# Self-attention setup: the relative-distance iota per quadrant, its completion tickets, and the shared list of partition slices

A Trainium2 kernel in raw Bass, reviewed for correctness before it was run.

## The reference

~~~python
import numpy as np
import jax
import jax.numpy as jnp
def _softmax(x, axis=-1):
    return jax.nn.softmax(x, axis=axis)
def _gelu(x):
    return jax.nn.gelu(x, approximate=True)
def _silu(x):
    return jax.nn.silu(x)
def _sigmoid(x):
    return jax.nn.sigmoid(x)
def _layernorm(x, axis=-1, eps=1e-05):
    m = jnp.mean(x, axis=axis, keepdims=True)
    v = jnp.var(x, axis=axis, keepdims=True)
    return (x - m) / jnp.sqrt(v + eps)
def _scatter_add(tgt, idx, src, axis=0):
    return tgt.at[idx].add(src)
def _segment_sum(src, seg, n):
    return jax.ops.segment_sum(src, seg, n)
kernel_name = 'mk_perceiver_d1_seqx_r2_0a805f'
def setup_inputs(seed: int=0):
    np.random.seed(seed)
    _w = jnp.asarray
    def _rec_inputs():
        import jax
        import jax.numpy as jnp
        _rk = jax.random.key(seed)
        x = 7.22e-05 + 1 * jax.random.normal(jax.random.fold_in(_rk, 1), (64, 32, 512), jnp.float32)
        _lenS = 32 - jax.random.randint(jax.random.fold_in(_rk, 7), (64,), 0, max(1, 32 // 4) + 1, jnp.int32)
        _lenS2 = 257 - jax.random.randint(jax.random.fold_in(_rk, 8), (64,), 0, max(1, 257 // 4) + 1, jnp.int32)
        _ctx_768P = jax.random.normal(jax.random.fold_in(_rk, 11), (64, 16, 384), jnp.float32)
        _ctx_768c = jax.random.dirichlet(jax.random.fold_in(_rk, 511), 0.3 * jnp.ones((16,), jnp.float32), (64, 257))
        _ctx_768t = jnp.einsum('bsk,bkd->bsd', _ctx_768c, _ctx_768P)
        _ctx_768t = _ctx_768t * jax.lax.rsqrt(jnp.mean(jnp.square(_ctx_768t)) + 1e-12) * 0.953939
        ctx_768 = -0.000191848 + 0.999787 * (_ctx_768t + 0.3 * jax.random.normal(jax.random.fold_in(_rk, 611), (64, 257, 384), jnp.float32))
        return (x, ctx_768)
    x, ctx_768 = _rec_inputs()
    def _L0_xattn_setup():
        import jax, jax.numpy as jnp
        import numpy as np
        HEADS = 16
        DIM_HEAD = 64
        QUERY_DIM = 512
        CONTEXT_DIM = 384
        INNER = HEADS * DIM_HEAD
        SCALE = DIM_HEAD ** (-0.5)
        key = jax.random.key(seed)
        ks = jax.random.split(key, 7)
        B, Sq, Skv = (4, 1024, 1024)
        x = jax.random.normal(ks[0], (B, Sq, QUERY_DIM), dtype=jnp.float32)
        context = jax.random.normal(ks[1], (B, Skv, CONTEXT_DIM), dtype=jnp.float32)
        w_q = jax.random.normal(ks[2], (QUERY_DIM, INNER), dtype=jnp.float32) / np.sqrt(QUERY_DIM)
        w_k = jax.random.normal(ks[3], (CONTEXT_DIM, INNER), dtype=jnp.float32) / np.sqrt(CONTEXT_DIM)
        w_v = jax.random.normal(ks[4], (CONTEXT_DIM, INNER), dtype=jnp.float32) / np.sqrt(CONTEXT_DIM)
        w_o = jax.random.normal(ks[5], (INNER, QUERY_DIM), dtype=jnp.float32) / np.sqrt(INNER)
        b_o = jax.random.normal(ks[6], (QUERY_DIM,), dtype=jnp.float32) * 0.02
        return {'x': x, 'context': context, 'w_q': w_q, 'w_k': w_k, 'w_v': w_v, 'w_o': w_o, 'b_o': b_o}
    _L0_xattn_all = _L0_xattn_setup()
    _L0_xattn_in = {k: v for k, v in _L0_xattn_all.items() if k in ('w_q', 'w_k', 'w_v', 'w_o', 'b_o')}
    del _L0_xattn_all
    def _L0_attn_setup():
        import jax, jax.numpy as jnp
        import numpy as np
        N_HEAD = 16
        NEG_INF = jnp.finfo(jnp.float32).min
        key = jax.random.key(seed)
        k1, k2, k3, k4 = jax.random.split(key, 4)
        B, T, C = (4, 1024, 512)
        x = jax.random.normal(k1, (B, T, C), dtype=jnp.float32)
        w_attn = jax.random.normal(k2, (C, 3 * C), dtype=jnp.float32) * C ** (-0.5)
        w_proj = jax.random.normal(k3, (C, C), dtype=jnp.float32) * C ** (-0.5)
        decay_raw = jax.random.normal(k4, (N_HEAD,), dtype=jnp.float32)
        return {'x': x, 'w_attn': w_attn, 'w_proj': w_proj, 'decay_raw': decay_raw}
    _L0_attn_all = _L0_attn_setup()
    _L0_attn_in = {k: v for k, v in _L0_attn_all.items() if k in ('w_attn', 'w_proj', 'decay_raw')}
    del _L0_attn_all
    def _L0_ffn_setup():
        import jax, jax.numpy as jnp
        import numpy as np
        MANT_BITS = 8
        _PWL_X = jnp.linspace(-4.0, 4.0, 33, dtype=jnp.float32)
        _PWL_Y = 0.5 * _PWL_X * (1.0 + jax.lax.erf(_PWL_X / jnp.sqrt(jnp.float32(2.0))))
        def float2fix(x, mantissa_bits):
            s = jnp.float32(2.0 ** mantissa_bits)
            q = jnp.round(x * s) / s
            return x + jax.lax.stop_gradient(q - x)
        def pwlin_gelu_basic(x, mantissa_bits_in, mantissa_bits_out):
            xq = float2fix(x, mantissa_bits_in)
            y = jnp.interp(xq, _PWL_X, _PWL_Y)
            y = jnp.where(xq > 4.0, xq, jnp.where(xq < -4.0, jnp.float32(0.0), y))
            return float2fix(y, mantissa_bits_out)
        key = jax.random.key(seed)
        k_x, k_w1, k_b1, k_w2, k_b2 = jax.random.split(key, 5)
        dim, ff_dim = (512, 2048)
        B, S = (32, 256)
        sc1 = 1.0 / np.sqrt(dim)
        sc2 = 1.0 / np.sqrt(ff_dim)
        return {'x': jax.random.normal(k_x, (B, S, dim), dtype=jnp.float32), 'w1': jax.random.uniform(k_w1, (dim, ff_dim), jnp.float32, -sc1, sc1), 'b1': jax.random.uniform(k_b1, (ff_dim,), jnp.float32, -sc1, sc1), 'w2': jax.random.uniform(k_w2, (ff_dim, dim), jnp.float32, -sc2, sc2), 'b2': jax.random.uniform(k_b2, (dim,), jnp.float32, -sc2, sc2)}
    _L0_ffn_all = _L0_ffn_setup()
    _L0_ffn_in = {k: v for k, v in _L0_ffn_all.items() if k in ('w1', 'b1', 'w2', 'b2')}
    del _L0_ffn_all
    return {'x': x, 'ctx_768': ctx_768, 'L0_xattn_w_q': _L0_xattn_in['w_q'], 'L0_xattn_w_k': _L0_xattn_in['w_k'], 'L0_xattn_w_v': _L0_xattn_in['w_v'], 'L0_xattn_w_o': _L0_xattn_in['w_o'], 'L0_xattn_b_o': _L0_xattn_in['b_o'], 'L0_attn_w_attn': _L0_attn_in['w_attn'], 'L0_attn_w_proj': _L0_attn_in['w_proj'], 'L0_attn_decay_raw': _L0_attn_in['decay_raw'], 'L0_ffn_w1': _L0_ffn_in['w1'], 'L0_ffn_b1': _L0_ffn_in['b1'], 'L0_ffn_w2': _L0_ffn_in['w2'], 'L0_ffn_b2': _L0_ffn_in['b2']}
def reference(x, ctx_768, L0_xattn_w_q, L0_xattn_w_k, L0_xattn_w_v, L0_xattn_w_o, L0_xattn_b_o, L0_attn_w_attn, L0_attn_w_proj, L0_attn_decay_raw, L0_ffn_w1, L0_ffn_b1, L0_ffn_w2, L0_ffn_b2):
    import jax
    import jax.numpy as jnp
    def _L0_xattn_ref(x, context, w_q, w_k, w_v, w_o, b_o):
        import jax, jax.numpy as jnp
        import numpy as np
        HEADS = 16
        DIM_HEAD = 64
        QUERY_DIM = 512
        CONTEXT_DIM = 384
        INNER = HEADS * DIM_HEAD
        SCALE = DIM_HEAD ** (-0.5)
        B, Sq, _ = x.shape
        Skv = context.shape[1]
        q = (x @ w_q).reshape(B, Sq, HEADS, DIM_HEAD).transpose(0, 2, 1, 3)
        k = (context @ w_k).reshape(B, Skv, HEADS, DIM_HEAD).transpose(0, 2, 1, 3)
        v = (context @ w_v).reshape(B, Skv, HEADS, DIM_HEAD).transpose(0, 2, 1, 3)
        sim = jnp.einsum('bhid,bhjd->bhij', q, k) * SCALE
        attn = jax.nn.softmax(sim, axis=-1)
        out = jnp.einsum('bhij,bhjd->bhid', attn, v)
        out = out.transpose(0, 2, 1, 3).reshape(B, Sq, INNER)
        return out @ w_o + b_o
    def _L0_attn_ref(x, w_attn, w_proj, decay_raw):
        import jax, jax.numpy as jnp
        import numpy as np
        N_HEAD = 16
        NEG_INF = jnp.finfo(jnp.float32).min
        B, T, C = x.shape
        H = N_HEAD
        D = C // H
        qkv = x @ w_attn
        q, k, v = jnp.split(qkv, 3, axis=-1)
        q = q.reshape(B, T, H, D).transpose(0, 2, 1, 3)
        k = k.reshape(B, T, H, D).transpose(0, 2, 1, 3)
        v = v.reshape(B, T, H, D).transpose(0, 2, 1, 3)
        idx = jnp.arange(T)
        causal = jnp.where(idx[None, :] > idx[:, None], NEG_INF, 0.0).astype(jnp.float32)
        decay = jax.nn.softplus(decay_raw)
        dist = jnp.maximum(idx[:, None] - idx[None, :], 0).astype(jnp.float32)
        log1p_dist = jnp.log1p(dist)
        logw = -jnp.log1p(decay[:, None, None] * log1p_dist)
        attn_mask = causal[None, :, :] + logw
        scores = jnp.einsum('bhqd,bhkd->bhqk', q, k) * (1.0 / jnp.sqrt(jnp.float32(D)))
        scores = scores + attn_mask[None]
        att = jax.nn.softmax(scores, axis=-1)
        y = jnp.einsum('bhqk,bhkd->bhqd', att, v)
        y = y.transpose(0, 2, 1, 3).reshape(B, T, C)
        return y @ w_proj
    def _L0_ffn_ref(x, w1, b1, w2, b2):
        import jax, jax.numpy as jnp
        import numpy as np
        MANT_BITS = 8
        _PWL_X = jnp.linspace(-4.0, 4.0, 33, dtype=jnp.float32)
        _PWL_Y = 0.5 * _PWL_X * (1.0 + jax.lax.erf(_PWL_X / jnp.sqrt(jnp.float32(2.0))))
        def float2fix(x, mantissa_bits):
            s = jnp.float32(2.0 ** mantissa_bits)
            q = jnp.round(x * s) / s
            return x + jax.lax.stop_gradient(q - x)
        def pwlin_gelu_basic(x, mantissa_bits_in, mantissa_bits_out):
            xq = float2fix(x, mantissa_bits_in)
            y = jnp.interp(xq, _PWL_X, _PWL_Y)
            y = jnp.where(xq > 4.0, xq, jnp.where(xq < -4.0, jnp.float32(0.0), y))
            return float2fix(y, mantissa_bits_out)
        h = jnp.einsum('bsd,df->bsf', x, w1) + b1
        h = float2fix(h, MANT_BITS)
        h = pwlin_gelu_basic(h, MANT_BITS, MANT_BITS)
        h = float2fix(h, MANT_BITS)
        out = jnp.einsum('bsf,fd->bsd', h, w2) + b2
        return float2fix(out, MANT_BITS)
    x = x + _L0_xattn_ref(_layernorm(x, axis=-1), ctx_768, L0_xattn_w_q, L0_xattn_w_k, L0_xattn_w_v, L0_xattn_w_o, L0_xattn_b_o)
    x = x + _L0_attn_ref(_layernorm(x, axis=-1), L0_attn_w_attn, L0_attn_w_proj, L0_attn_decay_raw)
    x = x + _L0_ffn_ref(_layernorm(x, axis=-1), L0_ffn_w1, L0_ffn_b1, L0_ffn_w2, L0_ffn_b2)
    return x
_drawn_inputs = setup_inputs
def setup_inputs(seed=0):
    import zlib
    import numpy as np
    out = dict(_drawn_inputs(seed))
    spreads = {}
    factors = {'L0_ffn_b1': 7.993, 'L0_ffn_b2': 5.894}
    for name, (base, spread) in spreads.items():
        noise = np.random.default_rng([zlib.crc32(name.encode()), seed]).standard_normal(out[name].shape)
        drawn = base * np.exp(spread * noise) if base else spread * noise
        out[name] = jnp.asarray(drawn.astype(out[name].dtype))
    for name, factor in factors.items():
        out[name] = (out[name] * factor).astype(out[name].dtype)
    return out
~~~

## The kernel before

This version passed the check below.

Parts that the change does not touch are left out, as marked.

~~~python
from contextlib import ExitStack
import concourse.bass as bass
from concourse import mybir
F32 = mybir.dt.float32
F32R = mybir.dt.float32r
F16 = mybir.dt.float16
BF16 = mybir.dt.bfloat16
ALU = mybir.AluOpType
ACT = mybir.ActivationFunctionType
AX = mybir.AxisListType.X
P = 128
BANK = 512
QUAD = 32
HI, LO = 0, 1
COLUMNS_PER_US = 2400.0
EPS = 1e-5
ROUND = 1.5 * 2.0 ** 23
MASKED = -3.4028234663852886e38
B, T, C = 64, 32, 512
S, CC = 257, 384
HX, DX = 16, 64
HS, DS = 16, 32
F = 2048
ROWS = B * T
INNER = HX * DX
# ... lines 26 to 28 left out
class Step:
    def __init__(self, engine, order, parts, behind, ticket, us, lasts):
        self.engine, self.order, self.parts, self.ticket = engine, order, parts, ticket
        self.behind = {t for t in [*parts, *behind] if isinstance(t, Ticket)}
        self.us, self.lasts = us, lasts
class Engine:
# ... lines 35 to 61 left out
    def play(self, e):
        seen, last = {}, None
        for parts in self.queue:
            if self.one_by_one and last is not None:
                parts = [last, *parts]
            most = {}
            for p in parts:
                if isinstance(p, Ticket):
                    most[id(p.sem)] = max(most.get(id(p.sem), 0), p.value)
            for p in parts:
                if isinstance(p, Ticket):
                    value = most[id(p.sem)]
# ... lines 74 to 93 left out
class Phase:
# ... lines 95 to 102 left out
    def sem(self, name):
        self.n += 1
        return self.stack.enter_context(self.nc.semaphore(f"{self.name}_{name}_{self.n}"))
    def channel(self, name):
        return Channel(self, name)
    def sb(self, name, shape, dt=F32):
        return self.stack.enter_context(self.nc.sbuf_tensor(f"{self.name}_{name}", shape, dt))
    def banks(self, name, n):
        t = self.stack.enter_context(
            self.nc.psum_tensor(f"{self.name}_bank_{name}", [P, n, BANK], F32))
# ... lines 113 to 120 left out
    def settle(self):
# ... lines 122 to 134 left out
        for _ in self.steps:
# ... lines 136 to 139 left out
            free[engine] = start + s.us
            engine.queue.append(s.parts)
            for heir in heirs.get(s, []):
                ready[heir] = max(ready[heir], start + s.lasts + signal)
                missing[heir] -= 1
                if not missing[heir]:
                    waiting[heir.engine].append((ready[heir], heir))
            inc = s.parts[-1][2]
            s.ticket.value = values[s.ticket.sem] = values.get(s.ticket.sem, 0) + inc
    def __exit__(self, *error):
# ... lines 150 to 192 left out
def identity(ph):
# ... lines 194 to 196 left out
    t = ph.pool.do(lambda e: e.affine_select(
        out=ident[:], in_=ident[:], compare_op=ALU.not_equal, fill=1.0, base=0,
        pattern=[[-1, P]], channel_multiplier=1))
    return ident, t
class LayerNorm:
# ... lines 202 to 259 left out
def cross_weights(ph, w_k, w_v, wk, wv, raw, ident, ident_ready, banks):
    KC = CC // P
    SCALE = DX ** -0.5
# ... lines 263 to 289 left out
def queries(nc, x_rows, w_q, w_k, w_v, wk, wv, q_dram):
    G = 512
    with Phase(nc, "p1") as ph:
        ident, ident_ready = identity(ph)
        xs = ph.slots("x", 4, [P, C], dma=True)
        zts = ph.slots("zt", 2, [P, 2, C // P, G], F32R)
        qs = ph.slots("q", 3, [P, G], dma=True)
        norm = LayerNorm(ph, ident, ident_ready, ph.banks("turn", 2))
        outs = ph.banks("out", 4)
# ... lines 299 to 308 left out
        for r in range(tiles):
            normalise(0, r)
        raw = ph.slots("raw", 2, [P, INNER], dma=True)
        wq, wq_ready = load_weight(ph, "wq", w_q, (KT, INNER), raw)
        n = 0
# ... lines 314 to 335 left out
def cross_attention(nc, ctx_dram, wk, wv, q_dram, o_dram):
    GB = 8
    GR = GB * T
    KC = CC // P
    SP = S // P
    assert S == SP * P + 1
    HT = P // T
    NT = HX // HT
    SW = S + 1
    assert DX == 64
    STACK = 2 * QUAD + 1
    with Phase(nc, "p2") as ph:
        pe, act, dve, pool, sp = ph.pe, ph.act, ph.dve, ph.pool, ph.sp
        ident, ident_ready = identity(ph)
        qo = ph.sb("qo", [P, 2, KC, GB, HX, T], F32R)
        q_in = ph.slots("q_in", 4, [P, GR], dma=True)
        ctx_in = ph.slots("ctx_in", 2, [P, SP, CC], dma=True)
        odd_in = ph.slots("odd_in", 2, [STACK, CC], dma=True)
        ctx = ph.slots("ctx", 2, [P, 2, SP, CC], F32R)
        odd = ph.slots("odd", 2, [STACK, CC], F32R)
        ctxt = ph.slots("ctxt", 2, [P, 2, KC, SW], F32R)
        PW = SP * P + STACK
# ... lines 358 to 360 left out
        oddp = ph.slots("oddp", 2, [STACK, 2 * P], F32R)
        o_out = ph.slots("o_out", 2, [DX, GR], dma=True)
        small = ph.slots("small", 4, [P, 4])
        b_score = ph.banks("score", 3)
# ... lines 365 to 376 left out
        def load_context(b):
# ... lines 378 to 383 left out
            for s in range(3):
                o.ready += [sp.load(o.channel, lambda e, s=s: e.dma_start(
                    o.tile[s * QUAD:s * QUAD + 1, :], ctx_dram[b, SP * P:S, :]))]
        def split_context(b):
            c, o = ctx_in[b % 2], odd_in[b % 2]
# ... lines 389 to 396 left out
            lo = pool.do(lambda e: e.tensor_tensor(
                w.tile[2 * QUAD:STACK, :], o.tile[2 * QUAD:STACK, :],
                f32(w.tile[2 * QUAD:STACK, :]), ALU.subtract), 0.96)
            w.ready = [hi, lo]
            c.free += n.ready
            o.free += w.ready
        def turn_context(b, k):
            c, o, t = ctx_in[b % 2], odd_in[b % 2], ctxt[b % 2]
            cols = slice(k * P, (k + 1) * P)
            if k == 0:
                t.ready = []
# ... lines 408 to 419 left out
        def scores(b, tile):
# ... lines 421 to 423 left out
            gb = b % GB
            heads = slice(tile * HT, (tile + 1) * HT)
            terms = [x for k in range(KC) for x in three(
                lambda h, k=k: qo[:, h, k, gb, heads, :].rearrange("p h t -> p (h t)"),
# ... lines 428 to 432 left out
            dve.wait(done, *st.free)
            top = dve.do(lambda e: e.tensor_reduce(neg_max, src, AX, ALU.max, negate=True), 0.33)
            act.wait(top, *p.free)
            exp = act.do(lambda e: e.activation(p.tile[:, 0:S], src, ACT.Exp, bias=neg_max,
# ... lines 437 to 442 left out
            two = pool.do(lambda e: e.tensor_scalar(
                p.tile[:, tail + QUAD:tail + STACK:QUAD],
                p.tile[:, tail:tail + 1].to_broadcast([P, 2]), inv, None, ALU.mult), 0.3)
            pool.wait(two)
# ... lines 447 to 474 left out
            b_oddp.free = row.ready = [hi, lo]
        def mix(b, half):
            n, w, main, row = ctx[b % 2], odd[b % 2], probt[half], oddp[half]
            gb = b % GB
            heads = slice(half * 2 * HT, (half + 1) * 2 * HT)
            reads = []
            for m in range(KC):
                cols = slice(m * P, (m + 1) * P)
                bank = b_out[counts["out"] % len(b_out)]
                counts["out"] += 1
                terms = [x for s in range(SP) for x in three(
                    lambda h, s=s: n.tile[:, h, s, cols],
                    lambda h, s=s: main.tile[:, h, s, :])]
                terms.append((w.tile[:, cols], row.tile[:]))
                done = matmuls(ph, bank.tile[:, 0:2 * P], terms, [
                    *n.ready, *w.ready, *main.ready, *row.ready, *bank.free])
                reads.append(done)
                dst = [qo[:, h, m, gb, heads, :].rearrange("p h t -> p (h t)") for h in (HI, LO)]
                bank.free = list(split(ph, bank.tile[:, 0:2 * P], *dst, [done]))
                o_ready[half] += bank.free
            main.free = row.free = reads
            n.free = w.free = [*(n.free if half else []), *reads]
        def load_queries(g, h):
            slot = q_in[counts["q"] % len(q_in)]
            counts["q"] += 1
            src = q_dram[h * DX:(h + 1) * DX, g * GR:(g + 1) * GR]
            sp.wait(*slot.free)
            slot.ready = [sp.load(slot.channel, lambda e, side=side: e.dma_start(
                slot.tile[side * DX:(side + 1) * DX, :], src)) for side in range(2)]
            return slot
        def project_queries(raw, h, qo_free):
            halves = q[h % 2]
            raw.free = q_halves = list(split(
                ph, raw.tile[:], halves.tile[:, HI, :], halves.tile[:, LO, :],
                [*raw.ready, *halves.free], lo_engine=pool))
            halves.free = []
            for m in range(KC):
                bank = boundary[counts["edge"] % len(boundary)]
                counts["edge"] += 1
                lhs = wk[:, h, m * P:(m + 1) * P]
                done = matmuls(ph, bank.tile[:, 0:GR], [(lhs, halves.tile[:, HI, :]),
                                                        (lhs, halves.tile[:, LO, :])],
                               [*q_halves, *bank.free])
                halves.free.append(done)
                src = bank.tile[:, 0:GR].rearrange("p (b t) -> p b t", b=GB)
                bank.free = list(split(ph, src, qo[:, HI, m, :, h, :], qo[:, LO, m, :, h, :],
                                       [done, *qo_free]))
                q_ready[h // HT] += bank.free
        def project_values(g, h):
            bank, o = boundary[counts["edge"] % len(boundary)], o_out[h % 2]
            counts["edge"] += 1
            out = bank.tile[0:DX, 0:GR]
            terms = [x for k in range(KC) for x in three(
                lambda s, k=k: wv[:, s, k, h * DX:(h + 1) * DX],
                lambda s, k=k: qo[:, s, k, :, h, :])]
            done = matmuls(ph, out, terms, [*o_ready[h // (2 * HT)], *bank.free])
            act.wait(done, *o.free)
            bank.free = [act.do(lambda e: e.activation(o.tile[:], out, ACT.Copy), 0.27)]
            sp.wait(*bank.free)
            dst = o_dram[h * DX:(h + 1) * DX, g * GR:(g + 1) * GR]
            o.free = [ph.store(sp, o.channel, lambda e: e.dma_start(dst, o.tile[:]))]
            return done
        groups = B // GB
        load_context(0)
        for g in range(groups + 1):
            q_ready = [[] for _ in range(NT)]
            for slot in q:
                slot.free = list(probt[0].free)
            ahead = [load_queries(g, h) for h in range(3)] if g < groups else []
            for h in range(HX):
                if g < groups and h + 3 < HX:
                    ahead.append(load_queries(g, h + 3))
                read = [project_values(g - 1, h)] if g > 0 else []
                if g < groups:
                    project_queries(ahead[h], h, read)
            if g == groups:
                break
            probt[0].free = [t for slot in q for t in slot.free]
            o_ready = [[], []]
            if g == 0:
                split_context(0)
                for k in range(KC):
                    turn_context(0, k)
                load_context(1)
            last = None
            for b in range(g * GB, (g + 1) * GB + 1):
                own = b < (g + 1) * GB
                more = own and b + 1 < B
                now = []
                for half in range(2):
                    if last is not None:
                        turn_probs(half, last[2 * half:2 * half + 2])
                    if own:
                        now.append(scores(b, 2 * half))
                    if more:
                        turn_context(b + 1, 2 * half)
                    if own:
                        now.append(scores(b, 2 * half + 1))
                    if more and half == 0:
                        turn_context(b + 1, 1)
                    if last is not None:
                        mix(b - 1, half)
                if more:
                    split_context(b + 1)
                if own and b + 2 < B:
                    load_context(b + 2)
                last = now
def cross_output(nc, x_rows, w_o, b_o, o_dram, x1_dram, w_attn, w_proj, wattn, wproj):
    KO = INNER // P
    with Phase(nc, "p3") as ph:
        raw = ph.slots("raw", 4, [P, C], dma=True)
        wo, wo_ready = load_weight(ph, "wo", w_o, (KO, C), raw)
        bias = ph.sb("bias", [P, C])
        bias_ready = ph.sp.load(ph.channel("bias"), lambda e: e.dma_start(
            bias[:], b_o[None, :].to_broadcast([P, C])))
        G = 256
        o_in = ph.slots("o_in", 2, [P, KO, G], dma=True)
        os_ = ph.slots("o", 2, [P, 2, KO, G], F32R)
        xs = ph.slots("x", 3, [P, C], dma=True)
        outs = ph.banks("out", 3)
        for g in range(ROWS // G):
            o, src = os_[g % 2], o_in[g % 2]
            ph.sp.wait(*src.free)
            got = ph.sp.load(src.channel, lambda e, src=src, g=g: e.dma_start(
                src.tile[:], o_dram[:, g * G:(g + 1) * G].rearrange("(k p) r -> p k r", p=P)), 6.0)
            before, o.ready = o.free, []
            for k in range(KO):
                o.ready += split(ph, src.tile[:, k, :], o.tile[:, HI, k, :], o.tile[:, LO, k, :],
                                 [got, *before])
            src.free = o.ready
            reads = []
            for r in range(G // P):
                n = g * (G // P) + r
                x, bank = xs[n % 3], outs[n % 3]
                ph.sp.wait(*x.free)
                x_got = ph.sp.load(x.channel, lambda e, x=x, n=n: e.dma_start(
                    x.tile[:], x_rows[n * P:(n + 1) * P, :]))
                terms = [t for k in range(KO) for t in three(
                    lambda h, k=k: o.tile[:, h, k, r * P:(r + 1) * P], lambda h, k=k: wo[:, h, k, :])]
                done = matmuls(ph, bank.tile, terms, [*wo_ready, *o.ready, *bank.free])
                reads.append(done)
                ph.pool.wait(x_got, bias_ready)
                t = ph.pool.do(lambda e, x=x: e.tensor_tensor(x.tile[:], x.tile[:], bias[:], ALU.add))
                ph.dve.wait(done, t)
                added = ph.dve.do(lambda e, x=x, bank=bank: e.tensor_tensor(
                    x.tile[:], bank.tile, x.tile[:], ALU.add))
                bank.free = [added]
                ph.sp.wait(added)
                x.free = [ph.store(ph.sp, x.channel, lambda e, x=x, n=n: e.dma_start(
                    x1_dram[n * P:(n + 1) * P, :], x.tile[:]))]
            o.free = reads
            if g < 3:
                cols = slice(g * C, (g + 1) * C)
                load_weight(ph, None, w_attn[:, cols], (C // P, C), raw, out=wattn[:, :, :, cols])
            elif g == 3:
                load_weight(ph, None, w_proj, (C // P, C), raw, out=wproj)
def self_attention(nc, x1_dram, wattn, wproj, decay_raw, x2_dram):
    G = 512
    NR = G // P
    NB = P // T
    HG = P // DS
    NG = HS // HG
    KT = C // P
    SCALE = 1.0 / float(DS) ** 0.5
    assert T == QUAD and DS == QUAD and NB == 4 and HG == 4
    with Phase(nc, "p4") as ph:
        act, dve, pool, sp = ph.act, ph.dve, ph.pool, ph.sp
        ident, ident_ready = identity(ph)
        zt = Slot(ph.sb("zt", [P, 2, KT, G], F32R))
        qt = Slot(ph.sb("qt", [P, 2, NG, G], F32R))
        RH = 2
        keys = ph.slots("keys", 3, [P, 2, RH, HG, P], F32R)
        vs = ph.slots("v", NR, [P, 2, C], F32R)
        sc = ph.slots("scores", NR, [P, HS, T])
        HH = HS // 2
        pt = ph.slots("pt", 3, [P, 2, HH, P], F32R)
        y_raw = ph.slots("y_raw", 2, [P, NG, P])
        yt = ph.slots("yt", 2, [P, 2, NG, P], F32R)
        xs = ph.slots("x", NR, [P, C], dma=True)
        ys = ph.slots("y", 2, [P, C], dma=True)
        norm = LayerNorm(ph, ident, ident_ready, ph.banks("turn", 1))
        def normalise(g, r):
            x, row = xs[r], g * G + r * P
            if r == 0:
                zt.before, zt.free, zt.ready = zt.free, [], []
            sp.wait(*x.free)
            got = sp.load(x.channel, lambda e: e.dma_start(x.tile[:], x1_dram[row:row + P, :]))
            last, halves = norm(x.tile[:], [got], zt.tile, zt.before, r * P)
            x.free = [last]
            zt.ready += halves
        for r in range(NR):
            normalise(0, r)
        for slot in [*keys, *pt]:
            slot.free = [pool.do(lambda e, slot=slot: e.memset(f32(slot.tile[:]), 0.0), 2.0)]
        mask = ph.sb("mask", [P, HS, T])
        dist = ph.sb("dist", [P, T])
        late = ph.sb("late", [P, T])
        dec = ph.sb("decay", [P, HS])
        tmp = ph.sb("decay_tmp", [P, HS])
        tmp2 = ph.sb("decay_tmp2", [P, HS])
        for q in range(NB):
            part = dist[q * QUAD:(q + 1) * QUAD, :]
            t = pool.do(lambda e, part=part: e.iota(
                part, [[-1, T]], base=0, channel_multiplier=1,
                allow_small_or_imprecise_dtypes=True))
        got = sp.load(ph.channel("decay"), lambda e: e.dma_start(
            dec[:], decay_raw[None, :].to_broadcast([P, HS])))
        dve.wait(t)
        t_late = dve.do(lambda e: e.tensor_scalar(late[:], dist[:], 0.0, MASKED, ALU.is_lt, ALU.mult))
        dve.wait(t_late)
        t = dve.do(lambda e: e.tensor_scalar(dist[:], dist[:], 0.0, None, ALU.max))
        act.wait(t)
        t_log = act.do(lambda e: e.activation(dist[:], dist[:], ACT.Ln, bias=1.0))
        dve.wait(got)
        t = dve.do(lambda e: e.tensor_scalar(tmp[:], dec[:], 0.0, None, ALU.max))
        dve.wait(t)
        t = dve.do(lambda e: e.scalar_tensor_tensor(
            out=tmp2[:], in0=dec[:], scalar=0.0, in1=tmp[:], op0=ALU.min, op1=ALU.subtract))
        act.wait(t)
        t = act.do(lambda e: e.activation(tmp2[:], tmp2[:], ACT.Exp))
        act.wait(t)
        t = act.do(lambda e: e.activation(tmp2[:], tmp2[:], ACT.Ln, bias=1.0))
        dve.wait(t)
        t = dve.do(lambda e: e.tensor_tensor(dec[:], tmp[:], tmp2[:], ALU.add))
        dve.wait(t, t_log)
        t = dve.do(lambda e: e.tensor_tensor(
            mask[:], dist[:, None, :].to_broadcast([P, HS, T]),
            dec[:, :, None].to_broadcast([P, HS, T]), ALU.mult))
        act.wait(t)
        t = act.do(lambda e: e.activation(mask[:], mask[:], ACT.Ln, bias=1.0))
        dve.wait(t)
        mask_ready = dve.do(lambda e: e.scalar_tensor_tensor(
            out=mask[:], in0=mask[:], scalar=-1.0,
            in1=late[:, None, :].to_broadcast([P, HS, T]), op0=ALU.mult, op1=ALU.add))
        mm = ph.banks("mm", 2)
        b_sc = ph.banks("sc", 2)
        b_pv = ph.banks("pv", 3)
        small = ph.slots("soft", 2, [P, 3, HS])
        turned_probs = ph.slots("turned", 2, [P, HS, T])
        parts = [slice(j * QUAD, (j + 1) * QUAD) for j in range(NB)]
        count = {"mm": 0, "sc": 0, "pv": 0, "keys": 0, "pt": 0}
        def next_of(slots, key):
            count[key] += 1
            return slots[(count[key] - 1) % len(slots)]
        def project_queries(m):
            if m == 0:
                qt.before, qt.free, qt.ready = qt.free, [], []
            bank = next_of(mm, "mm")
            terms = [t for k in range(KT) for t in three(
                lambda h, k=k: wattn[:, h, k, m * P:(m + 1) * P],
                lambda h, k=k: zt.tile[:, h, k, :])]
            done = matmuls(ph, bank.tile, terms, [*zt.ready, *bank.free])
            zt.free.append(done)
            bank.free = list(split(ph, bank.tile, qt.tile[:, HI, m, :], qt.tile[:, LO, m, :],
                                   [done, *qt.before]))
            qt.ready += bank.free
        def project_keys(m):
            bank = next_of(mm, "mm")
            terms = [t for k in range(KT) for t in three(
                lambda h, k=k: wattn[:, h, k, C + m * P:C + (m + 1) * P],
                lambda h, k=k: zt.tile[:, h, k, :])]
            bank.ready = [matmuls(ph, bank.tile, terms, [*zt.ready, *bank.free])]
            zt.free += bank.ready
            return bank
        def lay_keys(bank, half):
            slot = next_of(keys, "keys")
            src = bank.tile[:, half * RH * P:(half + 1) * RH * P].rearrange(
                "p (r k) -> p r k", r=RH)
            act.wait(*bank.ready, *slot.free)
            his = [act.do(lambda e, part=part, j=j: e.activation(
                slot.tile[part, HI, :, j, :], src[part], ACT.Copy), 0.27)
                for j, part in enumerate(parts)]
            dve.wait(*his, *slot.free)
            los = [dve.do(lambda e, part=part, j=j: e.tensor_tensor(
                slot.tile[part, LO, :, j, :], src[part], f32(slot.tile[part, HI, :, j, :]),
                ALU.subtract), 0.34) for j, part in enumerate(parts)]
            bank.ready = bank.free = los
            slot.ready, slot.free = [*his, *los], []
            return slot
        def project_values(r):
            v, bank = vs[r], next_of(b_pv, "pv")
            terms = [t for k in range(KT) for t in three(
                lambda h, k=k: zt.tile[:, h, k, r * P:(r + 1) * P],
                lambda h, k=k: wattn[:, h, k, 2 * C:3 * C])]
            done = matmuls(ph, bank.tile, terms, [*zt.ready, *bank.free])
            zt.free.append(done)
            bank.free = v.ready = list(split(ph, bank.tile, v.tile[:, HI, :], v.tile[:, LO, :],
                                             [done, *v.free]))
            v.free = []
        def scores(m, r, slot):
            bank, s, rh = next_of(b_sc, "sc"), sc[r], r % RH
            terms = three(lambda h: qt.tile[:, h, m, r * P:(r + 1) * P],
                          lambda h: slot.tile[:, h, rh, :, :].rearrange("p h k -> p (h k)"))
            done = matmuls(ph, bank.tile, terms, [*qt.ready, *slot.ready, *bank.free])
            qt.free.append(done)
            slot.free.append(done)
            if m == 0:
                s.before, s.ready = s.free, []
            heads = slice(m * HG, (m + 1) * HG)
            src = bank.tile.rearrange("p (h k) -> p h k", h=HG)
            act.wait(done, *s.before)
            bank.free = [act.do(lambda e, part=part: e.activation(
                s.tile[part, heads, :], src[part, :, part], ACT.Copy, scale=SCALE), 0.17)
                for part in parts]
            pool.wait(*bank.free, mask_ready)
            s.ready.append(pool.do(lambda e: e.tensor_tensor(
                s.tile[:, heads, :], s.tile[:, heads, :], mask[:, heads, :], ALU.add), 0.4))
        def softmax(r):
            s, st = sc[r], small[r % 2]
            top, total, inv = (st.tile[:, i, :] for i in range(3))
            wide = lambda a: a[:, :, None].to_broadcast([P, HS, T])
            dve.wait(*s.ready, *st.free)
            t = dve.do(lambda e: e.tensor_reduce(top, s.tile[:], AX, ALU.max), 0.6)
            pool.wait(t)
            t = pool.do(lambda e: e.tensor_tensor(s.tile[:], s.tile[:], wide(top), ALU.subtract), 1.2)
            act.wait(t)
            t = act.do(lambda e: e.activation(s.tile[:], s.tile[:], ACT.Exp), 0.52)
            dve.wait(t)
            t = dve.do(lambda e: e.tensor_reduce(total, s.tile[:], AX, ALU.add), 0.6)
            dve.wait(t)
            t = dve.do(lambda e: e.reciprocal(inv, total), 0.08)
            pool.wait(t)
            t = pool.do(lambda e: e.tensor_tensor(s.tile[:], s.tile[:], wide(inv), ALU.mult), 1.2)
            st.free = [t]
            turned = turned_probs[r % 2]
            dve.wait(t, *turned.free)
            t = dve.do(lambda e: e.transpose(turned.tile[:], s.tile[:]), 0.6)
            s.free = [t]
            turned.ready, turned.free = [t], []
        def lay_probs(r, half):
            turned, slot = turned_probs[r % 2], next_of(pt, "pt")
            heads = slice(half * HH, (half + 1) * HH)
            act.wait(*turned.ready, *slot.free)
            his = [act.do(lambda e, part=part: e.activation(
                slot.tile[part, HI, :, part], turned.tile[part, heads, :], ACT.Copy), 0.3)
                for part in parts]
            dve.wait(*his, *slot.free)
            los = [dve.do(lambda e, part=part: e.tensor_tensor(
                slot.tile[part, LO, :, part], turned.tile[part, heads, :],
                f32(slot.tile[part, HI, :, part]), ALU.subtract), 0.34) for part in parts]
            slot.ready, slot.free = [*his, *los], []
            turned.free += slot.ready
            return slot
        def mix(r, half, slot):
            v, y = vs[r], y_raw[r % 2]
            if half == 0:
                y.before, y.ready = y.free, []
            for i in range(NG // 2):
                m, own = half * NG // 2 + i, slice(i * HG, (i + 1) * HG)
                bank = next_of(b_pv, "pv")
                terms = three(lambda h: v.tile[:, h, m * P:(m + 1) * P],
                              lambda h: slot.tile[:, h, own, :].rearrange("p h q -> p (h q)"))
                done = matmuls(ph, bank.tile, terms, [*v.ready, *slot.ready, *bank.free])
                slot.free.append(done)
                v.free.append(done)
                act.wait(done, *y.before)
                bank.free = [act.do(lambda e, m=m, j=j, part=part, bank=bank: e.activation(
                    y.tile[part, m, :], bank.tile[part, j * P:(j + 1) * P], ACT.Copy), 0.17)
                    for j, part in enumerate(parts)]
                y.ready += bank.free
        def finish(g, r):
            y_halves, bank, y = yt[r % 2], next_of(mm, "mm"), ys[r % 2]
            row, heads_out = g * G + r * P, y_raw[r % 2]
            y_halves.ready = heads_out.free = list(split(
                ph, heads_out.tile[:], y_halves.tile[:, HI], y_halves.tile[:, LO],
                [*heads_out.ready, *y_halves.free]))
            sp.wait(*y.free)
            got = sp.load(y.channel, lambda e: e.dma_start(y.tile[:], x1_dram[row:row + P, :]))
            terms = [t for k in range(KT) for t in three(
                lambda h, k=k: y_halves.tile[:, h, k, :], lambda h, k=k: wproj[:, h, k, :])]
            done = matmuls(ph, bank.tile, terms, [*y_halves.ready, *bank.free])
            y_halves.free = [done]
            dve.wait(done, got)
            added = dve.do(lambda e: e.tensor_tensor(y.tile[:], bank.tile, y.tile[:], ALU.add), 0.6)
            bank.free = [added]
            sp.wait(added)
            y.free = [ph.store(sp, y.channel, lambda e: e.dma_start(
                x2_dram[row:row + P, :], y.tile[:]))]
        groups = ROWS // G
        for g in range(groups):
            for m in range(NG):
                project_queries(m)
            bank = project_keys(0)
            now = [lay_keys(bank, half) for half in range(NR // RH)]
            for m in range(NG):
                more = m + 1 < NG
                bank = project_keys(m + 1) if more else None
                ahead = []
                for half, slot in enumerate(now):
                    if more:
                        ahead.append(lay_keys(bank, half))
                    for r in range(half * RH, (half + 1) * RH):
                        scores(m, r, slot)
                now = ahead
            for r in range(NR):
                project_values(r)
            now = None
            for r in range(NR + 1):
                ahead = []
                if r < NR:
                    softmax(r)
                    if g + 1 < groups:
                        normalise(g + 1, r)
                for half in range(2):
                    if r < NR:
                        ahead.append(lay_probs(r, half))
                    if r:
                        mix(r - 1, half, now[half])
                if r:
                    finish(g, r - 1)
                now = ahead
def feed_forward(nc, x2_dram, w_1, b_1, w_2, b_2, out_rows):
    G = 512
    NR = G // P
    KT, KF = C // P, F // P
    SETS = 3
    LAG = 2
    FIX = 256.0
    STEP = 64.0
    LAST = 1024.0
    X4 = FIX / STEP
    SNAP = 1.5 * 2.0 ** 15
    with Phase(nc, "p5") as ph:
        pe, act, dve, pool, sp = ph.pe, ph.act, ph.dve, ph.pool, ph.sp
        ident, ident_ready = identity(ph)
        w1 = ph.sb("w1", [P, 2, KT, F], F32R)
        w2 = ph.sb("w2", [P, 2, KF, C], F32R)
        b1 = ph.sb("b1", [P, KF])
        b2 = ph.sb("b2", [P, C])
        quarter = ph.sb("quarter", [P, 1])
        base = ph.sb("base", [P, 1])
        raw = ph.slots("raw", 2, [P, C], dma=True)
        xs = ph.slots("x", 3, [P, C], dma=True)
        zts = ph.slots("zt", 2, [P, 2, KT, G], F32R)
        ht = ph.slots("ht", 2, [P, 2, G], F32R)
        a_ = ph.slots("a", SETS, [P, G])
        n_ = ph.slots("n", SETS, [P, G])
        u_ = ph.slots("u", SETS, [P, G], F16)
        v_ = ph.slots("v", SETS, [P, G], BF16)
        g0_ = ph.slots("g0", SETS, [P, G])
        got = sp.load(ph.channel("b1"), lambda e: e.dma_start(
            b1[:], b_1.rearrange("(f p) -> p f", p=P), allow_slow_non_contiguous=True))
        b2_ready = sp.load(ph.channel("b2"), lambda e: e.dma_start(
            b2[:], b_2[None, :].to_broadcast([P, C])))
        dve.wait(got)
        b1_ready = dve.do(lambda e: e.tensor_scalar(b1[:], b1[:], FIX, None, ALU.mult))
        consts = [pool.do(lambda e: e.memset(base[:], SNAP / (X4 * FIX))),
                  pool.do(lambda e: e.memset(quarter[:], (SNAP - X4 * STEP) / (X4 * FIX)))]
        w1_ready, w2_ready = [], []
# ... lines 924 to 932 left out
        def load_weights(c):
            cols = slice(c * C, (c + 1) * C)
            w1_ready.append([t for k in range(KT) for t in load_block(
                w_1[k * P:(k + 1) * P, cols], w1[:, :, k, cols])])
# ... lines 937 to 943 left out
        def up(zt, f):
# ... lines 945 to 966 left out
            act.wait(t_v, *consts, *g0.free)
            t_g0 = act.do(lambda e: e.activation(g0.tile[:], v.tile[:], ACT.Gelu, bias=base[:],
                                                 scale=-1.0 / (X4 * FIX)), 0.6)
            act.wait(t_v, t_u, *consts)
# ... lines 971 to 1069 left out
def build(nc, x, ctx_768, L0_xattn_w_q, L0_xattn_w_k, L0_xattn_w_v, L0_xattn_w_o, L0_xattn_b_o,
# ... lines 1071 to 1074 left out
    q_dram = nc.dram_tensor("q", [INNER, ROWS], F32, kind="Internal").ap()
    o_dram = nc.dram_tensor("o", [INNER, ROWS], F32, kind="Internal").ap()
    x1_dram = nc.dram_tensor("x1", [ROWS, C], F32, kind="Internal").ap()
    x2_dram = nc.dram_tensor("x2", [ROWS, C], F32, kind="Internal").ap()
    with ExitStack() as weights:
        wk = weights.enter_context(nc.sbuf_tensor("wk_stack", [P, HX, CC], F32R))
        wv = weights.enter_context(nc.sbuf_tensor("wv_halves", [P, 2, CC // P, INNER], F32R))
        queries(nc, x_rows, L0_xattn_w_q, L0_xattn_w_k, L0_xattn_w_v, wk, wv, q_dram)
        cross_attention(nc, ctx_768, wk, wv, q_dram, o_dram)
    with ExitStack() as weights:
        wattn = weights.enter_context(nc.sbuf_tensor("wattn", [P, 2, C // P, 3 * C], F32R))
        wproj = weights.enter_context(nc.sbuf_tensor("wproj", [P, 2, C // P, C], F32R))
# ... lines 1087 to 1090 left out
_INS = ["x", "ctx_768", "L0_xattn_w_q", "L0_xattn_w_k", "L0_xattn_w_v", "L0_xattn_w_o",
        "L0_xattn_b_o", "L0_attn_w_attn", "L0_attn_w_proj", "L0_attn_decay_raw", "L0_ffn_w1",
        "L0_ffn_b1", "L0_ffn_w2", "L0_ffn_b2"]
_OUTS = [((B, T, C), "float32")]
def kernel(**inputs):
# ... lines 1096 to 1101 left out
    for name in _INS:
        a = _np.ascontiguousarray(inputs[name])
        arrays[f"in_{name}_dram"] = a
        args.append(nc.dram_tensor(f"in_{name}_dram", a.shape, _mybir.dt.from_np(a.dtype), kind="ExternalInput").ap())
    for i, (shape, dtype) in enumerate(_OUTS):
        dt = _mybir.dt.from_np(_np.dtype(dtype))
        args.append(nc.dram_tensor(f"out_{i}_dram", shape, dt, kind="ExternalOutput").ap())
# ... lines 1109 to 1113 left out
~~~

## The change

The self-attention phase builds a table `dist` of query index minus key index, one 32-partition quadrant at a time, before it derives the causal mask and the decay term. The change collects the tickets of all four `iota` steps in `counted` and makes the first VectorE reader wait for all of them. Every quadrant is then an explicit dependency of the reader for the list scheduler. It also moves the quadrant slices `parts` up, so that the setup and the later copies share one definition.

~~~diff
--- before.py
+++ after.py
@@ -671,16 +671,15 @@
         late = ph.sb("late", [P, T])
         dec = ph.sb("decay", [P, HS])
         tmp = ph.sb("decay_tmp", [P, HS])
         tmp2 = ph.sb("decay_tmp2", [P, HS])
-        for q in range(NB):
-            part = dist[q * QUAD:(q + 1) * QUAD, :]
-            t = pool.do(lambda e, part=part: e.iota(
-                part, [[-1, T]], base=0, channel_multiplier=1,
-                allow_small_or_imprecise_dtypes=True))
+        parts = [slice(j * QUAD, (j + 1) * QUAD) for j in range(NB)]
+        counted = [pool.do(lambda e, part=part: e.iota(
+            dist[part, :], [[-1, T]], base=0, channel_multiplier=1,
+            allow_small_or_imprecise_dtypes=True)) for part in parts]
         got = sp.load(ph.channel("decay"), lambda e: e.dma_start(
             dec[:], decay_raw[None, :].to_broadcast([P, HS])))
-        dve.wait(t)
+        dve.wait(*counted)
         t_late = dve.do(lambda e: e.tensor_scalar(late[:], dist[:], 0.0, MASKED, ALU.is_lt, ALU.mult))
         dve.wait(t_late)
         t = dve.do(lambda e: e.tensor_scalar(dist[:], dist[:], 0.0, None, ALU.max))
         act.wait(t)
@@ -710,9 +709,8 @@
         b_sc = ph.banks("sc", 2)
         b_pv = ph.banks("pv", 3)
         small = ph.slots("soft", 2, [P, 3, HS])
         turned_probs = ph.slots("turned", 2, [P, HS, T])
-        parts = [slice(j * QUAD, (j + 1) * QUAD) for j in range(NB)]
         count = {"mm": 0, "sc": 0, "pv": 0, "keys": 0, "pt": 0}
         def next_of(slots, key):
             count[key] += 1
             return slots[(count[key] - 1) % len(slots)]
~~~

## The check

The check is the build for the chip, then a run in the instruction-level simulator with its race detector on. The run must end, and the outputs must be finite and agree with the reference within bounds. The ways it can end:

A. it passes
B. a data race: two accesses to the same memory (SBUF, PSUM or DRAM) that nothing orders, a PSUM bank conflict among them
C. a semaphore race: a wait that different increments can meet, or an increment or clear that is not ordered with a wait and can change what the wait sees
D. deadlock or hang: instructions wait on each other for ever, whether the build finds the cycle, the simulator stops, or the run times out
E. NaN or inf turns up in an output or on the way
F. wrong values: finite, but they differ from the reference by more than the check allows
G. a read of memory that was never written or still holds another tile's data, or an access out of bounds
H. the build refuses the kernel: no space, an operand or instruction that the hardware rules do not allow, or a check of the builder such as low-precision accumulation
I. the chip stops the program with an error

## The review, before the run

**Ordering of `dist` (the changed edge).** The writers are four `iota` steps on pool, one per quadrant. The first reader is the VectorE step that makes `late`. The old code waited on one ticket, the last in program order, although the reader takes all 128 partitions. The new line is `dve.wait(*counted)`, so the reader inherits from all four steps. `settle` may reorder steps and assigns ticket values in the order it plays them, so naming all four is the safer form.

**Counts.** `play` computes `most[id(p.sem)] = max(...)` over the parts and then takes `value = most[id(p.sem)]`. If the iotas land at pool values v+1 to v+4, the wait is for v+4. If `settle` permutes them or places other pool steps between, the wait is still for the largest of the four. A counting semaphore reaches that value only after every earlier pool increment. The page "GPSIMD Engine Reference" in the Trainium skill says an instruction completes only when all eight cores are done, so the wait covers each quadrant. Four tickets of one engine in one wait is already normal here: `dve.wait(*his, *slot.free)` passes four ScalarE tickets.

**Deadlock.** The new edges run from earlier pool steps to a later DVE step. The iotas wait on nothing from DVE, so no cycle appears. `behind` is a set of tickets, so four distinct ones raise the reader's missing count by four, and each iota releases one.

**Later uses of `dist`.** The clamp with `ALU.max` waits `t_late`. The ScalarE `Ln` waits the clamp. The mask multiply waits `t` and `t_log`. All are unchanged.

**Leftover name `t`.** The old loop left `t` bound to the last iota. After the change the first use of `t` is the result of the `ALU.max` step, which assigns it first. Nothing reads a stale or unbound `t`.

**Late binding.** The lambda binds `part=part` and slices `dist[part, :]` when played. `dist` is bound once in the function and never rebound, so the view is the right one. The slice equals the old `dist[q * QUAD:(q + 1) * QUAD, :]`.

**Scope of `parts`.** It needs only `NB` and `QUAD`, both available by then. The uses in `lay_keys`, `scores`, `lay_probs` and `mix` come later, and nothing in this function reassigns it. Comprehension variables do not leak.

**Values.** The pattern `[[-1, T]]`, `base=0`, `channel_multiplier=1` and the four 32-partition starts are the same. Each quadrant still holds p − t with p from 0 to 31, so mask and decay do not change. All 128 partitions are written before a read.

**Side effect on the schedule.** The first three iotas now have an heir, so a priority rule based on dependants could move them or nearby pool work. This is the place that deserves the least trust, because a moved order could expose another undeclared edge. The rest of the phase was checked for one:
- The `keys` and `pt` memsets go into `slot.free`, and both the ScalarE and DVE writers wait on it.
- `lay_keys` chains the two halves of a bank through `bank.ready = bank.free = los`, so ScalarE and VectorE do not meet in one PSUM bank.
- `scores` waits `mask_ready` on pool, and `softmax` waits `*s.ready`.
- `st.free` is the final multiply, and `turned.free` collects both halves.
- `zt.before`, `qt.before` and `y.before` carry all earlier readers.
- `finish` frees its bank with `added`.

No missing edge was found there.

**Space and legality.** No buffer, bank or semaphore is added. The iota operands keep their shapes, dtype and quadrant-aligned starts.

Chances: A 96%, B 1%, C 0.5%, D 0.5%, E 0.3%, F 0.5%, G 0.4%, H 0.6%, I 0.2%.

Forecast: A

## The result

The version passed the check.

## Which parts matter

Each of these was run through the same check:

- the change without its part at lines 714 to 714 (from `parts = [slice(j * QUAD, (j + 1) * QUAD) for j in range(NB)]`) of the kernel before: passed the check

## Why

The only new ordering is on `dist`. Four pool steps write it, one 32-partition quadrant each. The first reader is the VectorE step that makes `late`, and it takes all 128 partitions. `dve.wait(*counted)` names the ticket of every writer, so the reader depends on each of them whatever order `settle` gives the pool queue.

In `play`, tickets of one semaphore fold together: `most[id(p.sem)] = max(most.get(id(p.sem), 0), p.value)`. If pool's steps count on one semaphore, which the printed lines do not show, the four tickets become one target, the value of whichever iota `settle` placed last. With increments of one, no pool step between them and a first value of v+1, that target is v+4.

The target covers the earlier iotas if pool steps complete in queue order. The Trainium skill's page "GPSIMD Engine Reference" says each core takes up the next instruction after its share of the one before, and that an instruction completes only when all eight cores are done. It follows, though the page does not say so outright, that a later iota should not complete before an earlier one.

The old code waited on the last iota's ticket alone. That covers the other three only if they were played no later than it. The old version passed, so in its schedule nothing detectable came of this. The printed lines do not show whether `settle` ever played them in another order, so it is open whether the change closed a real gap or only stated an order that already held.

Later users of `dist` keep their edges. The in-place `ALU.max` follows `dve.wait(t_late)`, the ScalarE `Ln` waits for the clamp, and the mask product follows `dve.wait(t, t_log)`.

The values are the same. `dist[part, :]` covers the same rows as `dist[q * QUAD:(q + 1) * QUAD, :]`, with the same pattern, base and multiplier, so each quadrant still holds p − t for p from 0 to 31.

Moving `parts` changes nothing by itself. The version that kept the second definition at its old place passed too. Both definitions give equal slices, and every user after that point sees one or the other.

Three slips could have broken it; none was run.
- Keeping `dve.wait(t)` would have read a name with no value, because the loop that bound `t` is gone. Python would have stopped while this phase was being described, so there would have been no kernel to run.
- Dropping `part=part` from the lambda would matter if `do` keeps the lambda for `play`, as `engine.queue.append(s.parts)` suggests. All four iotas would then write the last quadrant, and the reader would meet unwritten partitions.
- Deleting the later `parts` without adding the earlier one would have left the copies without their slices.

The new dependencies may have moved pool work in the schedule. The pass shows that the order the scheduler chose is sound in the simulator; it does not show whether that order differs from the one before.

## On a chip

Nothing shown is a chip run, so a pass in the simulator leaves real timing open. For this edge the wait rests on an increment at completion, and the skill's page "GPSIMD Engine Reference" says completion needs every core done; whether `do` places its increment on the iota itself cannot be read here, because its lines are left out.

## The review in hindsight

The forecast was right. The deciding step was to follow four tickets through `play`: "the wait is still for the largest of the four". In a given schedule, with pool on one semaphore, the three tickets added to the existing wait can only raise or keep the target, and the printed iotas name no ticket from DVE, so the new edges close no cycle among the declared dependencies. The check of the leftover `t` mattered as well, since the removed loop used to bind that name, and the next reader comes after a fresh assignment.

One step was thinner than it reads. "A counting semaphore reaches that value only after every earlier pool increment" needs in-order completion on pool. The review cited that an instruction waits for all eight cores, but not that each core takes the instructions in turn; both are needed unless `play` runs pool `one_by_one`, which the printed lines do not show.

"`behind` is a set of tickets, so four distinct ones raise the reader's missing count by four" was inferred: the lines that fill `missing` are left out, and only `missing[heir] -= 1` and the `if not missing[heir]:` below it are printed. Naming the schedule's side effect as the least trusted place was reasonable. No run shows whether the schedule moved.

## What to carry to other kernels

When several steps fill parts of one buffer and a scheduler may reorder steps, check that the first reader of the whole buffer names every writer. If it names a single ticket, check what keeps that step from completing before the others: that they were queued before it on an engine that completes in order, or that it waits on them. When a loop is rewritten as a list, look for names it used to bind, such as a last ticket, and for closures that must bind their loop variable.
